# A change to a kernel

A Trainium2 kernel in raw Bass. Each change is traced through the code before it is run; then its result is given, and at the end why.

## The inputs

From the reference program:

~~~python
kernel_name = 'mk_seq_postln_d1_jaxref_r4_af8b33'
~~~

The reference program's inputs, by name, type and shape:

~~~text
L0_attn_x: float32 [8, 1024, 256]
L0_attn_Wq1: float32 [256, 256]
L0_attn_Wq2: float32 [256, 256]
L0_attn_Wk1: float32 [256, 256]
L0_attn_Wk2: float32 [256, 256]
L0_attn_Wv: float32 [512, 256]
L0_attn_Wc: float32 [256, 512]
L0_attn_gn_w: float32 [32]
L0_attn_gn_b: float32 [32]
L0_attn_gamma: float32 [32]
L0_attn_lq1: float32 [16, 1, 1]
L0_attn_lk1: float32 [16, 1, 1]
L0_attn_lq2: float32 [16, 1, 1]
L0_attn_lk2: float32 [16, 1, 1]
L0_ffn_wqkv: float32 [2, 256, 1536]
L0_ffn_q_scale: float32 [2, 64]
L0_ffn_k_scale: float32 [2, 64]
L0_ffn_wo: float32 [2, 512, 256]
L0_ffn_ln_g: float32 [2, 256]
L0_ffn_ln_b: float32 [2, 256]
L0_ffn_w1: float32 [2, 256, 1364]
L0_ffn_b1: float32 [2, 1364]
L0_ffn_w2: float32 [2, 682, 256]
L0_ffn_b2: float32 [2, 256]
~~~

## The kernel

This version passes the check below. Parts that the changes do not touch are left out, as marked.

~~~python
import math
from contextlib import ExitStack
import concourse.bass as bass
from concourse import mybir
F32 = mybir.dt.float32
BF16 = mybir.dt.bfloat16
ALU = mybir.AluOpType
ACT = mybir.ActivationFunctionType
AX_X = mybir.AxisListType.X
P = 128
EPS = 1e-5
NEG = -3.0e38
# ... lines 13 to 23 left out
LAYERS = 2
LHEADS = 8
LD = 64
WIN = 8
HID = 682
HB = 6
HP = -(-HID // HB)
NORM_SHIFT = 10
def done(n):
    return n + START
def sent(n):
    return 16 * n + START
# ... lines 36 to 44 left out
    for half in range(2):
# ... lines 46 to 63 left out
def program(nc, d, nb):
    with ExitStack() as ctx:
# ... lines 66 to 73 left out
        def sem(name):
            s = ctx.enter_context(nc.semaphore(name))
            counters.append(s)
            return s
        counters = []
        ps = ctx.enter_context(nc.psum_tensor("ps", [P, 8, 512], F32))
        psb = ps[:, :, :].bitcast(BF16)
        ones = sb("ones", [P, VC], F32)
        mean_w = sb("mean_w", [P, P], F32)
        eps_c = sb("eps_c", [P, 1], F32)
# ... lines 84 to 123 left out
        wqkv = sb("wqkv", [P, 2, 1536], F32)
        wo = sb("wo", [P, 4, 256], F32)
        w1 = sb("w1", [P, 2, 2, HB, HP], F32)
        w2 = sb("w2", [HP, HB, 256], F32)
        tabc = sb("tabc", [P, WIN, 4, LD], F32)
        tab = sb("tab", [P, WIN, 4, LD], F32)
        scl = sb("scl", [P, 4, LD], F32)
        lnp = sb("lnp", [P, 2, 2], F32)
        b1 = sb("b1", [HP, 2, HB], F32)
        b2 = sb("b2", [P, 2], F32)
        xin = sb("xin", [P, 2, 1024], F32)
        xs = sb("xs", [P, 2, 1025], F32)
        xm = sb("xm", [P, 2, 1025], F32)
# ... lines 137 to 151 left out
        ot = sb("ot", [P, 4, 1024], F32)
        cn = sb("cn", [P, 2, 1024], F32)
        sqf = sb("sqf", [P, 2, 512], F32)
        rlf = sb("rlf", [P, 512], F32)
        ge = sb("ge", [HP, 2, 512], F32)
        hh = sb("hh", [HP, 2, HB, 512], F32)
        xo = sb("xo", [P, 2, 1024], F32)
# ... lines 159 to 202 left out
        var_full = sem("var_full")
        lv_done = sem("lv_done")
        rs_done = sem("rs_done")
# ... lines 206 to 211 stand in the diff
        xs_ready = sem("xs_ready")
        xw_ready = sem("xw_ready")
        qk_full = sem("qk_full")
        v_full = sem("v_full")
        vt_done = sem("vt_done")
        sqw_done = sem("sqw_done")
# ... lines 218 to 222 left out
        ra_done = sem("ra_done")
# ... lines 224 to 227 left out
        tq_read = sem("tq_read")
        s_full = sem("s_full")
        s_read = sem("s_read")
# ... lines 231 to 234 left out
        t_read = sem("t_read")
        o_full = sem("o_full")
        o_read = sem("o_read")
        wo_full = sem("wo_full")
        xm_done = sem("xm_done")
        fm_full = sem("fm_full")
        fc_done = sem("fc_done")
        fs_done = sem("fs_done")
        fv_full = sem("fv_full")
        fl_done = sem("fl_done")
        fr_done = sem("fr_done")
        fn_done = sem("fn_done")
        hn_done = sem("hn_done")
        g_full = sem("g_full")
        a_full = sem("a_full")
        ge_done = sem("ge_done")
        hh_done = sem("hh_done")
        w2_full = sem("w2_full")
        xo_done = sem("xo_done")
        storedb = sem("storedb")
        z_ready = sem("z_ready")
        zsum_done = sem("zsum_done")
        storedc = sem("storedc")
        pe_passed = sem("pe_passed")
# ... lines 259 to 265 stand in the diff
            sp.dma_start(wqk[:], d["wqk"]).then_inc(w_ready, 16)
            sp.dma_start(wv[:], d["wv"]).then_inc(w_ready, 16)
            sp.dma_start(lam_in[:], d["lam"]).then_inc(w_ready, 16)
            sp.dma_start(gnp[:], d["gnp"]).then_inc(w_ready, 16)
            sp.dma_start(identf[:], d["identf"]).then_inc(w_ready, 16)
            sp.dma_start(wc[:], d["wc"]).then_inc(w_ready, 16)
            with sp.Fori(0, nb) as b:
                sp.wait_ge(z_done, done(b * 4))
                sp.dma_start(xt[:], d["x"][bass.ds(b, 1)].rearrange("a c p t -> p (a c) t")).then_inc(x_ready, 16)
                def operands(h):
                    u, c, p0 = h % UNROLL, h // 8, HS * (h % 8)
                    sp.wait_ge(low_done, done(b * 16 + 8 * c + 8))
                    sp.wait_ge(st_full, done((b * 16 + h - 3) * 16))
                    for s in range(6):
                        for t, parts, n in ((qt, Q_PARTS, 0), (kt, K_PARTS, 2)):
                            sp.dma_start(t[HS * s:HS * (s + 1), u, :, :],
# ... lines 282 to 288 left out
                def values_out(h):
# ... lines 290 to 293 left out
                    for a, t in ((0, ya), (1, yb)):
                        sp.dma_start(t[VC * (h % 4):VC * (h % 4 + 1), h // 4, :],
# ... lines 296 to 306 left out
                values_out(HEADS - 1)
                for half in range(2):
                    sp.wait_ge(norm_done, done(b * 2 + half + 1))
# ... lines 310 to 339 stand in the diff
                sp.dma_start(zc[:], d["sx"][bass.ds(b + LAYERS * nb, 1)].rearrange("a c p t -> p (a c) t")).then_inc(z_ready, 16)
                sp.dma_start(xin[:], d["sx"][bass.ds(b, 1)].rearrange("a c p t -> p (a c) t")).then_inc(z_ready, 16)
                for half in range(2):
                    sp.wait_ge(norm_done, done(nb * 2 + b * 2 + half + 1))
                    sp.dma_start(d["out"][bass.ds(b, 1), :, :, half * 512:half * 512 + 512].rearrange("a c p t -> p (a c) t"),
                                 zc[:, :, half * 512:half * 512 + 512]).then_inc(storedc, 16)
            sp.wait_ge(storedc, sent(nb * 2))
        @block.tensor
        def _(pe):
            pe.wait_ge(w_ready, sent(N_W))
            pe.wait_ge(const_ready, done(8))
            pe.wait_ge(ident_ready, done(1))
            def feature_norm(k, src, ready):
                for half in range(2):
                    ready(half)
                    for c in range(2):
                        mmi = pe.matmul(ps[:, 4 + half, :], mean_w[:], src[:, c, half * 512:half * 512 + 512],
                                        start=c == 0, stop=c == 1)
                    mmi.then_inc(mean_full, 1)
                for half in range(2):
                    pe.wait_ge(sq_done, done(k * 2 + half + 1))
                    for c in range(2):
                        mmi = pe.matmul(ps[:, 6 + half, :], mean_w[:], sq[:, c, :], start=c == 0, stop=c == 1)
                    mmi.then_inc(var_full, 1)
            with pe.Fori(0, nb) as b:
# ... lines 365 to 367 left out
                for s in range(QKV_SLOTS):
# ... lines 369 to 375 left out
                    for kc in range(2):
                        if 8 <= s < 16:
                            blk = s - 8
                            mmi = pe.matmul(ps[:, s % 4, :], xt[:, kc, blk * P:(blk + 1) * P], wv[:, kc, :],
                                            start=kc == 0, stop=kc == 1)
                        else:
                            c, n, half = k // 8, k % 8 // 2, k % 2
                            mmi = pe.matmul(ps[:, s % 4, :], wqk[:, kc, n, c, :], xt[:, kc, half * 512:half * 512 + 512],
# ... lines 384 to 398 left out
                def scores(g, u, kb, i):
                    if kb == 0 and i == 0:
                        pe.wait_ge(mrow_ready, sent(2 * g + 2))
                    pe.wait_ge(exp_done, done(g * 16 + 2 * kb + i - 1))
                    for half, lo, hi in halves(kb):
                        mmi = pe.matmul(ps[:, 2 * i + half, lo - half * 512:hi - half * 512],
                                        kt[0:KALL, u, i, kb * P:(kb + 1) * P], qt[0:KALL, u, i, lo:hi],
                                        start=True, stop=True)
                    mmi.then_inc(st_full, 1)
                def values(g, u, kb, n):
# ... lines 409 to 415 left out
                    for q in range(4):
                        i = q % 2
                        w = vs[:, u % 2, kb, i, :] if q < 2 else ones[:]
                        mmi = pe.matmul(ps[32 * q:32 * q + 32, 4 + half, lo - half * 512:hi - half * 512], w,
# ... lines 420 to 450 left out
                scores(h0, 0, 0, 0)
                scores(h0, 0, 0, 1)
                with pe.Fori(0, HEADS // UNROLL - 1) as j:
                    g0 = pe.snap(b * HEADS + j * UNROLL)
                    group(g0, pe.snap(g0 * SLOTS + AHEAD), False)
                g0 = pe.snap(b * HEADS + HEADS - UNROLL)
                group(g0, pe.snap(g0 * SLOTS + AHEAD), True)
                for n, (oc, half) in enumerate([(0, 0), (1, 0), (0, 1), (1, 1)]):
                    if n == 0:
                        pe.wait_ge(yn_done, done(b * 4 + 4))
                    for f in range(4):
                        mmi = pe.matmul(ps[:, n, :], wc[:, f, oc * P:(oc + 1) * P], ya[:, f, half * 512:half * 512 + 512],
                                        start=f == 0, stop=f == 3)
                    mmi.then_inc(out_full, 1)
                feature_norm(b, z, lambda half: pe.wait_ge(z_done, done(b * 4 + 2 * half + 2)))
            with pe.Fori(0, LAYERS) as l:
# ... lines 467 to 483 stand in the diff
                        pe.wait_ge(vt_done, done(W))
                        project(par, 2).then_inc(v_full, 1)
                    def transpose_qk(W, w):
                        pe.wait_ge(rot_done, done(W + 1))
                        pe.wait_ge(t_read, done(keys_slot(W, w)))
                        for hp in range(4):
                            mmi = pe.transpose(ps[:, 6, hp * P:(hp + 1) * P],
                                               rr[:, 1, 2 * hp:2 * hp + 2, :].rearrange("p h e -> p (h e)"), identf[:])
                        mmi.then_inc(t_full, 1)
                        pe.wait_ge(tq_read, done(W))
                        for hp in range(4):
                            mmi = pe.transpose(ps[:, 3, hp * P:(hp + 1) * P],
                                               rr[:, 0, 2 * hp:2 * hp + 2, :].rearrange("p h e -> p (h e)"), identf[:])
                        mmi.then_inc(tq_full, 1)
                    def scores(W, w, hp):
                        first = w == 0
                        if hp == 0:
                            pe.wait_ge(t_read, done(keys_slot(W, w) + 1))
                            pe.wait_ge(tq_read, done(W + 1))
                        pe.wait_ge(s_read, done(W * 4 + hp - 1))
                        n = P if first else 256
                        for q in range(2):
                            mmi = pe.matmul(ps[:, 4 + hp % 2, q * 256:q * 256 + n], qp[:, q, hp, :],
                                            kp[:, hp, :, :].rearrange("p a k -> p (a k)")[:, 0:n], start=True, stop=True)
                        mmi.then_inc(s_full, 1)
                    def transpose_p(W, w, hp):
                        slot = probs_slot(W, hp, w == WIN - 1)
                        pe.wait_ge(p_ready, done(W * 4 + hp + 1))
                        pe.wait_ge(t_read, done(slot))
                        for q in range(2):
                            for a in range(1 if w == 0 else 2):
                                mmi = pe.transpose(ps[:, 6, (2 * q + a) * P:(2 * q + a + 1) * P],
                                                   sm[:, hp % 2, q, a * P:(a + 1) * P], identf[:])
                        mmi.then_inc(t_full, 1)
                    def weigh(W, w, hp):
                        n = 1 if w == 0 else 2
                        if hp == 0:
                            pe.wait_ge(vt_done, done(W + 1))
                            pe.wait_ge(o_read, done(W))
                        pe.wait_ge(t_read, done(probs_slot(W, hp, w == WIN - 1) + 1))
                        for a in range(n):
                            for q in range(2):
                                mmi = pe.matmul(ps[64 * q:64 * q + 64, 7, hp * P:(hp + 1) * P],
# ... lines 527 to 533 stand in the diff
                        scores(W, w, 2)
                        weigh(W, w, 0)
# ... lines 536 to 541 stand in the diff
                        if more:
                            transpose_qk(W + 1, w + 1)
                        weigh(W, w, 2)
# ... lines 545 to 605 stand in the diff
        def _(act):
            act.wait_ge(w_ready, sent(N_W))
# ... lines 608 to 610 left out
            def feature_norm(k, src):
                for half in range(2):
                    act.wait_ge(cen_done, done(k * 2 + half + 1))
                    act.wait_ge(var_full, done(k * 2 + half))
                    act.activation(sq[:, :, :], src[:, :, half * 512:half * 512 + 512], ACT.Square).then_inc(sq_done, 1)
                    act.wait_ge(var_full, done(k * 2 + half + 1))
                    act.wait_ge(norm_done, done(k * 2 + half))
                    act.activation(rl[:, :], ps[:, 6 + half, :], ACT.Ln, bias=eps_c[:, 0:1]).then_inc(lv_done, 1)
                    act.wait_ge(lv_done, done(k * 2 + half + 1))
                    act.activation(rl[:, :], rl[:, :], ACT.Exp, scale=-0.5).then_inc(rs_done, 1)
            act.preload_act_table_set("natural_log_exp_and_others")
            with act.Fori(0, nb) as b:
# ... lines 623 to 672 left out
                with act.Fori(1, HEADS // UNROLL) as j:
                    group(act.snap(b * HEADS + j * UNROLL), False, False)
                g = act.snap(b * HEADS + HEADS - 1)
# ... lines 676 to 678 left out
                act.activation(gl[:, :], mv[:, :, 1], ACT.Ln, bias=eps_c[:, 0:1]).then_inc(gl_done, 1)
                act.wait_ge(gl_done, done(b + 1))
                act.activation(gl[:, :], gl[:, :], ACT.Exp, scale=-0.5).then_inc(gr_done, 1)
                feature_norm(b, z)
# ... lines 683 to 691 stand in the diff
                    def inverse_norms(W):
                        act.wait_ge(ssc_done, done(W + 1))
                        act.activation(lnn[:, :], rn[:, :], ACT.Ln).then_inc(lnq_done, 1)
                        act.wait_ge(lnq_done, done(W + 1))
                        act.wait_ge(rot_done, done(W))
                        act.activation(rn2[:, :], lnn[:, :], ACT.Exp, scale=-0.5).then_inc(rn_done, 1)
                    def values(W, par):
                        act.wait_ge(v_full, done(W + 1))
                        act.wait_ge(o_full, done(W * 4))
                        act.activation(vt[:, par, :], ps[:, 2, :], ACT.Copy).then_inc(vt_done, 1)
                    def place_qk(W, w):
                        act.wait_ge(t_full, done(keys_slot(W, w) + 1))
                        act.activation(kp[:, :, w % 2, :], ps[:, 6, :].rearrange("p (a k) -> p a k", a=4), ACT.Copy).then_inc(t_read, 1)
                        act.wait_ge(tq_full, done(W + 1))
                        for q in range(2):
                            rows = slice(64 * q, 64 * q + 64)
                            i = act.activation(qp[rows, q, :, :], ps[rows, 3, :].rearrange("p (a k) -> p a k", a=4), ACT.Copy)
                        i.then_inc(tq_read, 1)
                    def exps(W, w, hp):
                        act.wait_ge(s_read, done(W * 4 + hp + 1))
                        n = P if w == 0 else 256
                        for q in range(2):
                            i = act.activation(sm[:, hp % 2, q, 0:n], sm[:, hp % 2, q, 0:n], ACT.Exp, scale=-1.0,
                                               bias=mxw[:, hp, q:q + 1], accum_out=sumw[:, hp, q:q + 1])
                        i.then_inc(e_done, 1)
                    def place_p(W, w, hp):
                        act.wait_ge(t_full, done(probs_slot(W, hp, w == WIN - 1) + 1))
                        act.wait_ge(o_full, done(W * 4 + hp - 1))
                        n = 1 if w == 0 else 2
# ... lines 721 to 727 stand in the diff
                        values(W, w % 2)
                        place_p(W, w, 0)
                        exps(W, w, 2)
                        place_p(W, w, 1)
                        if w < WIN - 2:
                            squares(W + 2)
                        place_p(W, w, 2)
# ... lines 735 to 775 stand in the diff
        @block.vector
        def _(dve):
            dve.memset(mc[:, :, :, :], NEG).then_inc(const_ready, 1)
            dve.memset(kt[96:128, :, :, :], -1.0).then_inc(const_ready, 1)
            dve.wait_ge(w_ready, sent(N_W))
# ... lines 781 to 783 left out
            dve.tensor_scalar(lam_t[:, :, :], lam_t[:, :, :], 1.0, None, ALU.add).then_inc(lam_ready, 1)
# ... lines 785 to 787 left out
            dve.tensor_tensor(lam_t[:, 0, :], lam_t[:, 1, :], lam_t[:, 0, :], ALU.subtract).then_inc(lam_ready, 1)
            dve.wait_ge(lam_ready, done(5))
            dve.tensor_scalar(nlam[:, :, :], lam_t[:, 0, :].unsqueeze(2).broadcast_to([P, HEADS, VC]),
                              -LAMBDA_INIT, None, ALU.add).then_inc(lam_ready, 1)
# ... lines 792 to 807 left out
            with dve.Fori(0, nb) as b:
# ... lines 809 to 816 left out
                def piece(g, k, slot, parity):
                    r, c0, w, diag = PIECES[k % 12]
                    i, bank = k // 12, bank_of(parity)
# ... lines 820 to 893 left out
                dve.tensor_scalar(gb[:, :], gb[:, :], -1.0, gsc[:, 1:2], ALU.mult, ALU.add).then_inc(gb_done, 1)
                dve.wait_ge(gb_done, done(b + 1))
                for j in range(4):
                    dve.tensor_scalar(ya[:, j, :], ya[:, j, :], ga[:, j:j + 1], gb[:, j:j + 1],
                                      ALU.mult, ALU.add).then_inc(yn_done, 1)
                for n, (oc, half) in enumerate([(0, 0), (1, 0), (0, 1), (1, 1)]):
                    dve.wait_ge(out_full, done(b * 4 + n + 1))
                    dve.tensor_tensor(z[:, oc, half * 512:half * 512 + 512], ps[:, n, :],
                                      xt[:, oc, half * 512:half * 512 + 512], ALU.add).then_inc(z_done, 1)
                feature_norm(b, z)
# ... lines 904 to 917 stand in the diff
                        dve.reduce_sum(rn[:, :], sqw[:, :].rearrange("p (h e) -> p h e", e=LD), AX_X).then_inc(ssq_done, 1)
                        dve.wait_ge(ssq_done, done(W + 1))
                        dve.tensor_scalar(rn[:, :], rn[:, :], 1e-24, float(2 ** (2 * NORM_SHIFT)),
                                          ALU.max, ALU.mult).then_inc(ssc_done, 1)
                    def rotate(w, W, k):
                        src = ps[:, 0:2, :].rearrange("p a (h e) -> p a h e", e=LD)
                        t = tab[:, bass.ds(w, 1), :, :].rearrange("p w (a s) e -> p (w a) s e", s=2)
                        if k == 0:
                            dve.wait_ge(rsum_done, done(W))
                            dve.wait_ge(sqw_done, done(W + 1))
                            dve.tensor_tensor(ra[:, :, :, :], src, t[:, :, 0:1, :].broadcast_to([P, 2, LHEADS, LD]),
                                              ALU.mult).then_inc(ra_done, 1)
                        else:
                            if k == 1:
                                dve.wait_ge(tq_full, done(W))
                            lo, frm = (0, 32) if k == 1 else (32, 0)
                            dve.tensor_tensor(rr[:, :, :, lo:lo + 32], src[:, :, :, frm:frm + 32],
                                              t[:, :, 1:2, lo:lo + 32].broadcast_to([P, 2, LHEADS, 32]),
                                              ALU.mult).then_inc(ra_done, 1)
                    def largest(W, w, hp):
                        dve.wait_ge(s_full, done(W * 4 + hp + 1))
                        dve.wait_ge(t_full, done(W * 5 + (-1, 1, 2, 3)[hp]))
                        dve.sem_inc(dve_passed, 1)
                        n = P if w == 0 else 256
                        for q in range(2):
                            i = dve.tensor_tensor_reduce(out=sm[:, hp % 2, q, 0:n], in0=ps[:, 4 + hp % 2, q * 256:q * 256 + n],
                                                         in1=window[:, w % 2, 0:n], scale=-1.0, scalar=-NEG,
                                                         op0=ALU.add, op1=ALU.min, accum_out=mxw[:, hp, q:q + 1])
                        i.then_inc(s_read, 1)
                    def normalise(W, w, hp):
                        dve.wait_ge(e_done, done(W * 4 + hp + 1))
                        dve.reciprocal(sumw[:, hp, :], sumw[:, hp, :]).then_inc(rc_done, 1)
                        dve.wait_ge(rc_done, done(W * 4 + hp + 1))
                        n = P if w == 0 else 256
# ... lines 952 to 958 stand in the diff
                        largest(W, w, 2)
                        normalise(W, w, 2)
# ... lines 961 to 1018 stand in the diff
                feature_norm(b + nb, zc)
        @block.gpsimd
        def _(pool):
# ... lines 1022 to 1024 left out
            pool.memset(mean_w[:], 1.0 / 256).then_inc(const_ready, 1)
            pool.memset(eps_c[:], EPS).then_inc(const_ready, 1)
# ... lines 1027 to 1032 left out
            with pool.Fori(0, nb) as b:
# ... lines 1034 to 1078 left out
            with pool.Fori(0, LAYERS) as l:
                with pool.Fori(0, nb) as b:
                    W0 = pool.snap((l * nb + b) * WIN)
# ... lines 1082 to 1123 left out
    half = np.arange(0, LD, 2, dtype=f)
# ... lines 1125 to 1141 left out
    nb = f["attn_x"].shape[0]
# ... lines 1143 to 1155 left out
    w1 = f["ffn_w1"].reshape(LAYERS, 2, P, 2, HID)
    w1 = np.pad(w1, [(0, 0)] * 4 + [(0, pad)])
    out["w1"] = flat(w1.reshape(LAYERS, 2, P, 2, HB, HP).transpose(0, 2, 1, 3, 4, 5))
    w2 = np.pad(f["ffn_w2"], [(0, 0), (0, pad), (0, 0)])
    out["w2"] = flat(w2.reshape(LAYERS, HB, HP, 256).transpose(0, 2, 1, 3))
    b1 = np.pad(f["ffn_b1"].reshape(LAYERS, 2, HID), [(0, 0), (0, 0), (0, pad)])
# ... lines 1162 to 1166 left out
    scl = np.stack([qs, np.roll(qs, 32, 1), ks, np.roll(ks, 32, 1)], 1)
# ... lines 1168 to 1178 left out
    nb = laid["x"].shape[0]
# ... lines 1180 to 1184 left out
    d["sx"] = nc.dram_tensor("between_phases", (nb * (LAYERS + 1), 2, P, 1024), _mybir.dt.float32, kind="Internal").ap()
# ... lines 1186 to 1189 left out
~~~

## The check

Each version is built for the chip and then run in the instruction-level simulator with its race detector on. The run must end, and the outputs must be finite and agree with the reference within bounds. A version can fail by a data race, a semaphore race, a deadlock, NaN or inf, wrong values, a read of memory that it has not written, or a refusal by the build. The simulator fills memory that was never written with NaN and refuses most reads of bytes that still belong to an earlier tile.

## Change 1, to the kernel above

~~~diff
--- before.py
+++ after.py
@@ -206,6 +206,8 @@
         norm_done = sem("norm_done")
         stored = sem("stored")
         wl_ready = sem("wl_ready")
+        wf_ready = sem("wf_ready")
+        tab_ready = sem("tab_ready")
         k2_ready = sem("k2_ready")
         tab_done = sem("tab_done")
         xin_ready = sem("xin_ready")
@@ -259,7 +261,8 @@
         dve_passed = sem("dve_passed")
         pool_passed = sem("pool_passed")
         N_W = 6
-        N_L = 9
+        N_L = 2
+        N_F = 6
         block = ctx.enter_context(nc.Block())
         @block.sync
         def _(sp):
@@ -310,30 +313,42 @@
                     sp.dma_start(d["sx"][bass.ds(b, 1), :, :, half * 512:half * 512 + 512].rearrange("a c p t -> p (a c) t"),
                                  z[:, :, half * 512:half * 512 + 512]).then_inc(stored, 16)
             sp.wait_ge(stored, sent(nb * 2))
-            with sp.Fori(0, LAYERS) as l:
-                sp.wait_ge(storedb, sent(l * (nb * 2)))
-                for t, name in ((wqkv, "wqkv"), (tabc, "tabc"), (scl, "scl"), (wo, "wo"), (w1, "w1"), (w2, "w2"),
-                                (lnp, "lnp"), (b1, "b1"), (b2, "b2")):
-                    src = d[name] if name == "tabc" else d[name][bass.ds(l, 1)].rearrange("a p n -> p (a n)")
-                    if name != "tabc" and len(t.shape) > 2:
-                        axes = "ijkm"[:len(t.shape) - 1]
-                        src = src.rearrange(f"p ({' '.join(axes)}) -> p {' '.join(axes)}", **dict(zip(axes[1:], t.shape[2:])))
-                    sp.dma_start(t[:], src).then_inc(wl_ready, 16)
-                def load(b):
-                    lb = l * nb + b
-                    sp.wait_ge(xs_ready, done(lb))
-                    sp.dma_start(xin[:], d["sx"][bass.ds(lb, 1)].rearrange("a c p t -> p (a c) t")).then_inc(xin_ready, 16)
-                def store(b):
-                    lb = l * nb + b
-                    for half in range(2):
-                        sp.wait_ge(xo_done, done(lb * 4 + 2 * half + 2))
-                        sp.dma_start(d["sx"][bass.ds(lb + nb, 1), :, :, half * 512:half * 512 + 512].rearrange("a c p t -> p (a c) t"),
-                                     xo[:, :, half * 512:half * 512 + 512]).then_inc(storedb, 16)
-                load(0)
+            sp.dma_start(tabc[:], d["tabc"]).then_inc(tab_ready, 16)
+            def weights(l, tiles, signal):
+                for t, name in tiles:
+                    axes = " ".join("ijkm"[:len(t.shape) - 1])
+                    sizes = {x: n for x, n in zip("jkm", t.shape[2:])}
+                    src = d[name][bass.ds(l, 1)].rearrange("a p n -> p (a n)").rearrange(f"p ({axes}) -> p {axes}", **sizes)
+                    sp.dma_start(t[:], src).then_inc(signal, 16)
+            attention_tiles = ((wqkv, "wqkv"), (scl, "scl"))
+            ffn_tiles = ((wo, "wo"), (w1, "w1"), (w2, "w2"), (lnp, "lnp"), (b1, "b1"), (b2, "b2"))
+            def load(lb):
+                sp.wait_ge(xs_ready, done(lb))
+                sp.wait_ge(storedb, sent(lb * 2 - 3))
+                sp.dma_start(xin[:], d["sx"][bass.ds(lb, 1)].rearrange("a c p t -> p (a c) t")).then_inc(xin_ready, 16)
+            def store(lb):
+                for half in range(2):
+                    sp.wait_ge(xo_done, done(lb * 4 + 2 * half + 2))
+                    sp.dma_start(d["sx"][bass.ds(lb + nb, 1), :, :, half * 512:half * 512 + 512].rearrange("a c p t -> p (a c) t"),
+                                 xo[:, :, half * 512:half * 512 + 512]).then_inc(storedb, 16)
+            def layer(l, more):
                 with sp.Fori(0, nb - 1) as b:
-                    load(b + 1)
-                    store(b)
-                store(nb - 1)
+                    load(l * nb + b + 1)
+                    store(l * nb + b)
+                if more:
+                    sp.wait_ge(v_full, done((l + 1) * nb * WIN))
+                    sp.wait_ge(ra_done, done((l + 1) * nb * WIN * 3))
+                    weights(l + 1, attention_tiles, wl_ready)
+                    load((l + 1) * nb)
+                store(l * nb + nb - 1)
+                if more:
+                    weights(l + 1, ffn_tiles, wf_ready)
+            weights(0, attention_tiles, wl_ready)
+            load(0)
+            weights(0, ffn_tiles, wf_ready)
+            with sp.Fori(0, LAYERS - 1) as l:
+                layer(l, True)
+            layer(LAYERS - 1, False)
             sp.wait_ge(storedb, sent(LAYERS * nb * 2))
             with sp.Fori(0, nb) as b:
                 sp.wait_ge(storedc, sent(b * 2))
@@ -467,17 +482,18 @@
                 pe.wait_ge(k2_ready, done(5))
                 pe.wait_ge(wl_ready, sent((l + 1) * N_L))
                 pe.sem_inc(pe_passed, 1)
-                with pe.Fori(0, nb) as b:
-                    lb = pe.snap(l * nb + b)
+                if True:
                     def project(par, n):
                         for kc in range(2):
                             mmi = pe.matmul(ps[:, n, :], xw[:, par, kc, :], wqkv[:, kc, n * 512:n * 512 + 512],
                                             start=kc == 0, stop=kc == 1)
                         return mmi
-                    def queries_keys(W, par):
+                    def queries_keys(W, par, at=2, before=0):
                         pe.wait_ge(xw_ready, done(W + 1))
-                        pe.wait_ge(ra_done, done(W * 3))
-                        pe.wait_ge(sqw_done, done(W))
+                        if at < 2:
+                            pe.wait_ge(hh_done, done(before * 12))
+                        else:
+                            pe.wait_ge(ra_done, done(W * 3))
                         project(par, 0)
                         project(par, 1).then_inc(qk_full, 1)
                     def values(W, par):
@@ -527,7 +543,7 @@
                                                 vt[:, a, (2 * hp + q) * LD:(2 * hp + q + 1) * LD],
                                                 ptw[:, hp % 2, 2 * q + a, :], start=a == 0, stop=a == n - 1)
                         mmi.then_inc(o_full, 1)
-                    def attend(W, w):
+                    def attend(W, w, lb=None):
                         par, more = w % 2, w < WIN - 1
                         values(W, par)
                         transpose_p(W, w, 0)
@@ -536,6 +552,10 @@
                         transpose_p(W, w, 1)
                         if w < WIN - 2:
                             queries_keys(W + 2, par)
+                        elif w == WIN - 2:
+                            attention_out(lb, 0, 0)
+                        else:
+                            mean(lb, 0, 0)
                         scores(W, w, 3)
                         weigh(W, w, 1)
                         transpose_p(W, w, 2)
@@ -545,61 +565,97 @@
                         transpose_p(W, w, 3)
                         if more:
                             scores(W + 1, w + 1, 0)
+                        else:
+                            variance(lb, 0, 1)
                         weigh(W, w, 3)
                         if more:
                             scores(W + 1, w + 1, 1)
-                    W0 = pe.snap(lb * WIN)
-                    queries_keys(W0, 0)
-                    queries_keys(W0 + 1, 1)
-                    transpose_qk(W0, 0)
-                    scores(W0, 0, 0)
-                    scores(W0, 0, 1)
-                    attend(W0, 0)
-                    with pe.Fori(0, 2) as j:
-                        W1 = pe.snap(W0 + j * 2 + 1)
-                        attend(W1, 1)
-                        attend(W1 + 1, 2)
-                    for w in (5, 6, 7):
-                        attend(W0 + w, w)
-                    for n, (oc, half) in enumerate([(0, 0), (1, 0), (0, 1), (1, 1)]):
-                        if n == 0:
-                            pe.wait_ge(o_read, done(W0 + WIN))
-                            pe.wait_ge(tq_read, done(W0 + WIN))
-                        for f in range(4):
-                            mmi = pe.matmul(ps[:, n, :], wo[:, f, oc * P:(oc + 1) * P], ot[:, f, half * 512:half * 512 + 512],
-                                            start=f == 0, stop=f == 3)
-                        mmi.then_inc(wo_full, 1)
-                    for half in range(2):
+                    def attention_out(lb, half, bank):
+                        pe.wait_ge(wf_ready, sent((l + 1) * N_F))
+                        pe.wait_ge(o_read, done(lb * WIN + 4 * half + 4))
+                        if half == 0:
+                            pe.wait_ge(ra_done, done((lb + 1) * WIN * 3))
+                        else:
+                            pe.wait_ge(t_read, done((lb + 1) * WIN * 5))
+                        for oc in range(2):
+                            for f in range(4):
+                                mmi = pe.matmul(ps[:, bank + oc, :], wo[:, f, oc * P:(oc + 1) * P],
+                                                ot[:, f, half * 512:half * 512 + 512], start=f == 0, stop=f == 3)
+                            mmi.then_inc(wo_full, 1)
+                    def mean(lb, half, bank):
                         pe.wait_ge(xm_done, done(lb * 4 + 2 * half + 2))
+                        if half:
+                            pe.wait_ge(s_read, done((lb + 1) * WIN * 4))
                         for kc in range(2):
-                            mmi = pe.matmul(ps[:, 4 + half, :], mean_w[:],
+                            mmi = pe.matmul(ps[:, bank, :], mean_w[:],
                                             xm[:, kc, 1 - kc + half * 512:1 - kc + half * 512 + 512],
                                             start=kc == 0, stop=kc == 1)
                         mmi.then_inc(fm_full, 1)
-                    for half in range(2):
+                    def variance(lb, half, bank):
                         pe.wait_ge(fs_done, done(lb * 2 + half + 1))
                         for kc in range(2):
-                            mmi = pe.matmul(ps[:, 6 + half, :], mean_w[:], sqf[:, kc, :], start=kc == 0, stop=kc == 1)
+                            mmi = pe.matmul(ps[:, bank, :], mean_w[:], sqf[:, kc, :], start=kc == 0, stop=kc == 1)
                         mmi.then_inc(fv_full, 1)
-                    for half in range(2):
-                        pe.wait_ge(hn_done, done(lb * 4 + 2 * half + 2))
-                        for j in range(HB):
-                            k = half * HB + j
-                            for a, (full, free) in enumerate(((a_full, hh_done), (g_full, ge_done))):
-                                if k >= 2:
-                                    pe.wait_ge(free, done(lb * 12 + k - 1))
-                                for kc in range(2):
-                                    mmi = pe.matmul(ps[0:HP, 2 * a + k % 2, :], w1[:, kc, a, j, :],
-                                                    cn[:, kc, half * 512:half * 512 + 512], start=kc == 0, stop=kc == 1)
-                                mmi.then_inc(full, 1)
-                    for half in range(2):
+                    def hidden(lb, k):
+                        half, j = k // HB, k % HB
+                        if j == 0:
+                            pe.wait_ge(hn_done, done(lb * 4 + 2 * half + 2))
+                        if k == 0:
+                            pe.wait_ge(vt_done, done((lb + 1) * WIN))
+                            pe.wait_ge(tq_read, done((lb + 1) * WIN))
+                        for a, (full, free) in enumerate(((a_full, hh_done), (g_full, ge_done))):
+                            if k >= 2:
+                                pe.wait_ge(free, done(lb * 12 + k - 1))
+                            for kc in range(2):
+                                mmi = pe.matmul(ps[0:HP, 2 * a + k % 2, :], w1[:, kc, a, j, :],
+                                                cn[:, kc, half * 512:half * 512 + 512], start=kc == 0, stop=kc == 1)
+                            mmi.then_inc(full, 1)
+                    def ffn_out(lb, half):
                         pe.wait_ge(hh_done, done(lb * 12 + (half + 1) * HB))
                         for oc in range(2):
                             for j in range(HB):
                                 mmi = pe.matmul(ps[:, 4 + 2 * half + oc, :], w2[:, j, oc * P:(oc + 1) * P], hh[:, half, j, :],
                                                 start=j == 0, stop=j == HB - 1)
                             mmi.then_inc(w2_full, 1)
-                    pe.wait_ge(xo_done, done(lb * 4 + 4))
+                    def start_1(lb):
+                        queries_keys(lb * WIN, 0, 0, lb)
+                    def start_2(lb):
+                        W0 = lb * WIN
+                        pe.wait_ge(ra_done, done(W0 * 3 + 3))
+                        queries_keys(W0 + 1, 1, 1, lb)
+                        pe.wait_ge(xo_done, done(lb * 4))
+                        transpose_qk(W0, 0)
+                        scores(W0, 0, 0)
+                        scores(W0, 0, 1)
+                    def sequence(lb, more):
+                        W0 = pe.snap(lb * WIN)
+                        attend(W0, 0)
+                        with pe.Fori(0, 2) as j:
+                            W1 = pe.snap(W0 + j * 2 + 1)
+                            attend(W1, 1)
+                            attend(W1 + 1, 2)
+                        for w in (5, 6, 7):
+                            attend(W0 + w, w, lb)
+                        hidden(lb, 0)
+                        hidden(lb, 1)
+                        attention_out(lb, 1, 6)
+                        hidden(lb, 2)
+                        mean(lb, 1, 4)
+                        hidden(lb, 3)
+                        variance(lb, 1, 5)
+                        for k in range(4, 2 * HB):
+                            hidden(lb, k)
+                        ffn_out(lb, 0)
+                        if more:
+                            start_1(lb + 1)
+                        ffn_out(lb, 1)
+                        if more:
+                            start_2(lb + 1)
+                    start_1(l * nb)
+                    start_2(l * nb)
+                    with pe.Fori(0, nb - 1) as b:
+                        sequence(pe.snap(l * nb + b), True)
+                    sequence(pe.snap(l * nb + (nb - 1)), False)
             with pe.Fori(0, nb) as b:
                 feature_norm(b + nb, zc, lambda half: pe.wait_ge(zsum_done, done(b + 1)))
         @block.scalar
@@ -683,9 +739,8 @@
             with act.Fori(0, LAYERS) as l:
                 act.wait_ge(wl_ready, sent((l + 1) * N_L))
                 act.wait_ge(k2_ready, done(5))
-                with act.Fori(0, nb) as b:
-                    act.preload_act_table_set("natural_log_exp_and_others")
-                    lb = act.snap(l * nb + b)
+                act.preload_act_table_set("natural_log_exp_and_others")
+                if True:
                     def squares(W):
                         act.wait_ge(qk_full, done(W + 1))
                         act.activation(sqw[:, :], ps[:, 0:2, :].rearrange("p a q -> p (a q)"), ACT.Square).then_inc(sqw_done, 1)
@@ -721,7 +776,7 @@
                         act.activation(ptw[:, hp % 2, :, :].rearrange("p (q a) k -> p q a k", q=2)[:, :, 0:n, :],
                                        ps[:, 6, :].rearrange("p (q a k) -> p q a k", q=2, a=2)[:, :, 0:n, :],
                                        ACT.Copy).then_inc(t_read, 1)
-                    def attend(W, w):
+                    def attend(W, w, lb=None):
                         more = w < WIN - 1
                         exps(W, w, 0)
                         exps(W, w, 1)
@@ -735,41 +790,66 @@
                         exps(W, w, 3)
                         if more:
                             place_qk(W + 1, w + 1)
+                        else:
+                            squared_deviations(lb, 0)
                         place_p(W, w, 3)
                         if w < WIN - 2:
                             inverse_norms(W + 2)
-                    W0 = act.snap(lb * WIN)
-                    squares(W0)
-                    inverse_norms(W0)
-                    squares(W0 + 1)
-                    place_qk(W0, 0)
-                    inverse_norms(W0 + 1)
-                    attend(W0, 0)
-                    with act.Fori(0, 2) as j:
-                        W1 = act.snap(W0 + j * 2 + 1)
-                        attend(W1, 1)
-                        attend(W1 + 1, 2)
-                    for w in (5, 6, 7):
-                        attend(W0 + w, w)
-                    for half in range(2):
+                    def squared_deviations(lb, half):
                         act.wait_ge(fc_done, done(lb * 4 + 2 * half + 2))
-                        if half:
-                            act.wait_ge(fv_full, done(lb * 2 + half))
+                        act.wait_ge(fv_full, done(lb * 2 + half))
                         act.activation(sqf[:, :, :], cn[:, :, half * 512:half * 512 + 512], ACT.Square).then_inc(fs_done, 1)
+                    def inverse_deviation(lb, half, bank):
                         act.wait_ge(fv_full, done(lb * 2 + half + 1))
-                        if half:
-                            act.wait_ge(fn_done, done(lb * 2 + half))
-                        act.activation(rlf[:, :], ps[:, 6 + half, :], ACT.Ln, bias=eps_c[:, 0:1]).then_inc(fl_done, 1)
+                        act.wait_ge(fn_done, done(lb * 2 + half))
+                        act.activation(rlf[:, :], ps[:, bank, :], ACT.Ln, bias=eps_c[:, 0:1]).then_inc(fl_done, 1)
                         act.wait_ge(fl_done, done(lb * 2 + half + 1))
                         act.activation(rlf[:, :], rlf[:, :], ACT.Exp, scale=-0.5).then_inc(fr_done, 1)
+                    def scale_bias(lb, half):
                         act.wait_ge(fn_done, done(lb * 2 + half + 1))
                         for kc in range(2):
                             act.activation(cn[:, kc, half * 512:half * 512 + 512], cn[:, kc, half * 512:half * 512 + 512],
                                            ACT.Identity, scale=lnp[:, 0, kc:kc + 1], bias=lnp[:, 1, kc:kc + 1]).then_inc(hn_done, 1)
-                    for k in range(2 * HB):
+                    def gate(lb, k):
                         act.wait_ge(g_full, done(lb * 12 + k + 1))
                         act.wait_ge(hh_done, done(lb * 12 + k - 1))
-                        act.activation(ge[:, k % 2, :], ps[0:HP, 2 + k % 2, :], ACT.Gelu, bias=b1[:, 1, k % HB:k % HB + 1]).then_inc(ge_done, 1)
+                        act.activation(ge[:, k % 2, :], ps[0:HP, 2 + k % 2, :], ACT.Gelu,
+                                       bias=b1[:, 1, k % HB:k % HB + 1]).then_inc(ge_done, 1)
+                    def start(lb):
+                        W0 = lb * WIN
+                        squares(W0)
+                        inverse_norms(W0)
+                        squares(W0 + 1)
+                        place_qk(W0, 0)
+                        inverse_norms(W0 + 1)
+                    def sequence(lb, more):
+                        W0 = act.snap(lb * WIN)
+                        attend(W0, 0)
+                        with act.Fori(0, 2) as j:
+                            W1 = act.snap(W0 + j * 2 + 1)
+                            attend(W1, 1)
+                            attend(W1 + 1, 2)
+                        for w in (5, 6, 7):
+                            attend(W0 + w, w, lb)
+                        act.wait_ge(wf_ready, sent((l + 1) * N_F))
+                        inverse_deviation(lb, 0, 1)
+                        scale_bias(lb, 0)
+                        gate(lb, 0)
+                        gate(lb, 1)
+                        gate(lb, 2)
+                        squared_deviations(lb, 1)
+                        gate(lb, 3)
+                        inverse_deviation(lb, 1, 5)
+                        scale_bias(lb, 1)
+                        for k in range(4, 2 * HB):
+                            gate(lb, k)
+                        act.preload_act_table_set("natural_log_exp_and_others")
+                        if more:
+                            start(lb + 1)
+                    start(l * nb)
+                    with act.Fori(0, nb - 1) as b:
+                        sequence(act.snap(l * nb + b), True)
+                    sequence(act.snap(l * nb + (nb - 1)), False)
             act.preload_act_table_set("natural_log_exp_and_others")
             with act.Fori(0, nb) as b:
                 feature_norm(b + nb, zc)
@@ -904,14 +984,13 @@
             with dve.Fori(0, LAYERS) as l:
                 dve.wait_ge(wl_ready, sent((l + 1) * N_L))
                 dve.wait_ge(k2_ready, done(5))
+                dve.wait_ge(tab_ready, sent(1))
                 dve.tensor_tensor(tab[:, :, :, :].rearrange("p w a e -> p w (a e)"), tabc[:, :, :, :].rearrange("p w a e -> p w (a e)"),
                                   scl[:, :, :].rearrange("p a e -> p (a e)").unsqueeze(1).broadcast_to([P, WIN, 4 * LD]),
                                   ALU.mult).then_inc(tab_done, 1)
                 dve.wait_ge(tab_done, done(l + 1))
                 dve.sem_inc(dve_passed, 1)
-                with dve.Fori(0, nb) as b:
-                    lb = dve.snap(l * nb + b)
-                    W0 = dve.snap(lb * WIN)
+                if True:
                     def norms(W):
                         dve.wait_ge(sqw_done, done(W + 1))
                         dve.wait_ge(rot_done, done(W))
@@ -952,7 +1031,7 @@
                         for q in range(2):
                             i = dve.tensor_scalar(sm[:, hp % 2, q, 0:n], sm[:, hp % 2, q, 0:n], sumw[:, hp, q:q + 1], None, ALU.mult)
                         i.then_inc(p_ready, 1)
-                    def attend(W, w, at):
+                    def attend(W, w, at, lb=None):
                         largest(W, w, 1)
                         normalise(W, w, 0)
                         normalise(W, w, 1)
@@ -961,58 +1040,90 @@
                         largest(W, w, 3)
                         if w < WIN - 2:
                             norms(W + 2)
+                        if w == WIN - 1:
+                            centre(lb, 0, 0)
                         normalise(W, w, 3)
                         if w < WIN - 2:
                             for k in range(3):
                                 rotate(at + 2, W + 2, k)
+                        elif w == WIN - 2:
+                            residual(lb, 0, 0)
                         if w < WIN - 1:
                             largest(W + 1, w + 1, 0)
                         dve.wait_ge(o_full, done(W * 4 + 4))
                         dve.tensor_copy(ot[:, :, bass.ds(at * P, P)], ps[:, 7, :].rearrange("p (a q) -> p a q", a=4)).then_inc(o_read, 1)
-                    for k in range(3):
-                        rotate(0, W0, k)
-                    norms(W0)
-                    rotate(1, W0 + 1, 0)
-                    norms(W0 + 1)
-                    rotate(1, W0 + 1, 1)
-                    rotate(1, W0 + 1, 2)
-                    largest(W0, 0, 0)
-                    attend(W0, 0, 0)
-                    with dve.Fori(0, 2) as j:
-                        odd = dve.snap(j * 2 + 1)
-                        W1 = dve.snap(W0 + odd)
-                        attend(W1, 1, odd)
-                        attend(W1 + 1, 2, odd + 1)
-                    for w in (5, 6, 7):
-                        attend(W0 + w, w, w)
-                    for n, (oc, half) in enumerate([(0, 0), (1, 0), (0, 1), (1, 1)]):
-                        dve.wait_ge(wo_full, done(lb * 4 + n + 1))
-                        xh = xs[:, oc, 1 + half * 512:1 + half * 512 + 512]
-                        dve.tensor_tensor(xm[:, oc, 1 + half * 512:1 + half * 512 + 512], ps[:, n, :], xh, ALU.add).then_inc(xm_done, 1)
-                    dve.wait_ge(xm_done, done(lb * 4 + 4))
-                    for half in range(2):
+                    def residual(lb, half, bank):
+                        for oc in range(2):
+                            at = slice(1 + half * 512, 1 + half * 512 + 512)
+                            dve.wait_ge(wo_full, done(lb * 4 + 2 * half + oc + 1))
+                            dve.tensor_tensor(xm[:, oc, at], ps[:, bank + oc, :], xs[:, oc, at], ALU.add).then_inc(xm_done, 1)
+                    def centre(lb, half, bank):
+                        dve.wait_ge(xm_done, done(lb * 4 + 2 * half + 2))
                         dve.wait_ge(fm_full, done(lb * 2 + half + 1))
                         for kc in range(2):
                             dve.tensor_tensor(cn[:, kc, half * 512:half * 512 + 512],
                                               xm[:, kc, 1 - kc + half * 512:1 - kc + half * 512 + 512],
-                                              ps[:, 4 + half, :], ALU.subtract).then_inc(fc_done, 1)
-                    for half in range(2):
+                                              ps[:, bank, :], ALU.subtract).then_inc(fc_done, 1)
+                    def divide(lb, half):
                         ch = cn[:, :, half * 512:half * 512 + 512]
                         dve.wait_ge(fr_done, done(lb * 2 + half + 1))
                         dve.tensor_tensor(ch, ch, rlf[:, :].unsqueeze(1).broadcast_to([P, 2, 512]), ALU.mult).then_inc(fn_done, 1)
-                    for k in range(2 * HB):
+                    def gated(lb, k):
                         dve.wait_ge(a_full, done(lb * 12 + k + 1))
                         dve.wait_ge(ge_done, done(lb * 12 + k + 1))
                         dve.scalar_tensor_tensor(hh[:, k // HB, k % HB, :], ps[0:HP, k % 2, :], b1[:, 0, k % HB:k % HB + 1],
                                                  ge[:, k % 2, :], ALU.add, ALU.mult).then_inc(hh_done, 1)
-                    dve.wait_ge(storedb, sent(lb * 2))
-                    for half in range(2):
+                    def output(lb, half):
+                        dve.wait_ge(storedb, sent(lb * 2))
                         for oc in range(2):
                             dve.wait_ge(w2_full, done(lb * 4 + half * 2 + oc + 1))
                             dve.scalar_tensor_tensor(xo[:, oc, half * 512:half * 512 + 512], ps[:, 4 + 2 * half + oc, :],
                                                      b2[:, oc:oc + 1], xm[:, oc, 1 + half * 512:1 + half * 512 + 512],
                                                      ALU.add, ALU.add).then_inc(xo_done, 1)
-                    dve.wait_ge(xo_done, done(lb * 4 + 4))
+                    def start_1(lb):
+                        for k in range(3):
+                            rotate(0, lb * WIN, k)
+                        norms(lb * WIN)
+                    def start_2(lb):
+                        W0 = lb * WIN
+                        rotate(1, W0 + 1, 0)
+                        norms(W0 + 1)
+                        rotate(1, W0 + 1, 1)
+                        rotate(1, W0 + 1, 2)
+                        largest(W0, 0, 0)
+                    def sequence(lb, more):
+                        W0 = dve.snap(lb * WIN)
+                        attend(W0, 0, 0)
+                        with dve.Fori(0, 2) as j:
+                            odd = dve.snap(j * 2 + 1)
+                            W1 = dve.snap(W0 + odd)
+                            attend(W1, 1, odd)
+                            attend(W1 + 1, 2, odd + 1)
+                        for w in (5, 6, 7):
+                            attend(W0 + w, w, w, lb)
+                        divide(lb, 0)
+                        gated(lb, 0)
+                        gated(lb, 1)
+                        residual(lb, 1, 6)
+                        gated(lb, 2)
+                        centre(lb, 1, 4)
+                        gated(lb, 3)
+                        divide(lb, 1)
+                        for k in range(4, 2 * HB):
+                            gated(lb, k)
+                        output(lb, 0)
+                        if more:
+                            start_1(lb + 1)
+                        output(lb, 1)
+                        if more:
+                            start_2(lb + 1)
+                        else:
+                            dve.wait_ge(xo_done, done(lb * 4 + 4))
+                    start_1(l * nb)
+                    start_2(l * nb)
+                    with dve.Fori(0, nb - 1) as b:
+                        sequence(dve.snap(l * nb + b), True)
+                    sequence(dve.snap(l * nb + (nb - 1)), False)
             with dve.Fori(0, nb) as b:
                 dve.wait_ge(z_ready, sent(b * 2 + 2))
                 dve.tensor_tensor(zc[:], zc[:], xin[:], ALU.add).then_inc(zsum_done, 1)
~~~

### Trace

1. The diff, in order.
- Semaphores: `wf_ready` and `tab_ready` are added; `N_L` goes 9 to 2, `N_F` is 6.
- Sync: `tabc` loads once. Attention weights and FFN weights get separate signals. `load` now waits on `xs_ready` and `storedb, sent(lb * 2 - 3)`. The next layer's first load moves ahead of the current layer's last store.
- Tensor: `queries_keys` waits change. The FFN is cut into helpers using banks 0, 1, 4, 5, 6, 7 and merged with attention and the next sequence's start.
- Scalar: matching helpers, with a table preload before the layers and after the gates.
- Vector: `tab_ready` wait, then `residual`, `centre`, `divide`, `gated`, `output`, and `start_1`/`start_2`.

2. Weight tiles. `wl_ready` receives two DMAs per layer, and the readers wait `sent((l + 1) * 2)`, which is every DMA issued. The reload of `wqkv` waits for `v_full` and `ra_done` at the layer's end; every projection precedes the last `v_full` on the in-order matmul stream. `scl` is read before `tab_done`, which precedes all rotations, so `ra_done` covers it. `tabc` stays resident under a single 16. Closed.

3. FFN tiles. Six DMAs on `wf_ready`; PE and Scalar wait `sent((l + 1) * N_F)`. Does Vector read `b1` and `b2` without it? `gated` waits `a_full`, which PE raises after its own `wf_ready` wait in `attention_out`. The reload follows the last `store`, whose `xo_done` wait of `lb * 4 + 4` follows all readers of `w2`, `b1` and `b2`; `wo`, `w1` and `lnp` are finished through `hh_done`. Ordered.

4. Banks 0 to 3. At w=6, `attention_out(lb, 0, 0)` writes banks 0 and 1 after `ra_done, done((lb + 1) * WIN * 3)`. The squares also read them, but `rotate` with k=0 waits `sqw_done` before its `ra_done`, so the removed `sqw_done` wait is covered. `mean(lb, 0, 0)` waits for both residual reads through `xm_done`. `variance(lb, 0, 1)` follows through `fs_done`. `hidden(lb, 0)` waits `hn_done`, after the `centre` read and the Ln read, plus `vt_done` and `tq_read` for banks 2 and 3. For the next sequence, `start_1` waits `hh_done, done(before * 12)`; with lb+1=1 that is all 12 gated reads. These hold.

5. Banks 4 to 7. `attention_out(lb, 1, 6)` waits `t_read` 40 per sequence and `o_read` 8, which frees banks 6 and 7. `mean(lb, 1, 4)` waits all 32 `s_read`, freeing 4 and 5. `ffn_out(lb, 0)` writes 4 and 5 after `hh_done` 6, and PE has passed `hn_done` for half 1, which covers the reads of banks 4, 5, 6 and 7. `start_2` waits `xo_done, done(lb * 4)` before bank 6 and the score banks. The order is sound.

6. Cross-engine cycle? On PE: hidden 0, 1, output half 1, hidden 2, mean, hidden 3, variance. On Vector: gated 0, 1, residual, gated 2, centre, gated 3, divide. On Scalar: gate 0, 1, 2, squared deviations, gate 3, inverse deviation. Hidden 3 needs `hh_done` 2, already produced; gate 3 needs only `hh_done` 2. Each wait points backwards. `sqf` half 0 at lb waits `fv_full, done(lb * 2)`, the previous sequence's last. No cycle is visible. The pool lines are left out, so the `xs` refill is not judged.

7. DRAM buffer `sx` and `storedb`. `load(lb)` reads `sx[lb]`; `store(lb)` writes `sx[lb + nb]` in two halves, each raising `storedb` by 16. The old code waited `sent(l * (nb * 2))` at a layer start, every store issued. Which stores precede `load(lb)` on the sync queue now? In `layer`, `load(l * nb + b + 1)` precedes `store(l * nb + b)`, and the next layer's first load precedes the last store. So stores 0 to lb-2 are issued, which is 2*lb-2 DMAs. The wait asks for 2*lb-3.

8. First trips. lb=0: `sent(-3)`, nothing issued, met at once. lb=1: `sent(-1)`, met at once. lb=2: `sent(1)`, with both halves of `store(0)` issued, worth 32. lb=3: `sent(3)` against four issued. The last load stands the same way, one short of what is issued.

9. Can another line fix which increment meets it? Vector's `output(lb)` waits `storedb, sent(lb * 2)`. Before the stores of lb-2 are issued, `output(lb - 2)` has seen 2*lb-4 complete. So at `load(lb)` exactly two DMAs can be in flight, indices 2*lb-3 and 2*lb-2, and the threshold lies one above the settled count. The next drained wait is in `output(lb - 1)`, later in the sequence; `v_full`, `ra_done` and `xs_ready` say nothing about a store having landed. The Trainium skill's DMA page says completion is not first-in first-out per issuing engine, and that two DMAs in flight sharing one semaphore can fill each other's count. Either half, or a mixture of both, can meet this wait. Nothing closes it.

10. What does the wait protect? `sx[lb]` for a second-layer load is written by `store(lb - nb)`, complete at 2*(lb-nb)+2. With nb=2, `load(2)` needs both halves of `store(0)`, count 2, and waits for 1: the read of `sx[2]` could then overlap the write of its second half. With nb of 3 or more the count suffices for the data. The value of nb is set by `nb = laid["x"].shape[0]`. The ambiguous wait is there for any nb of at least 2.

11. Other `storedb` waits: Vector's `sent(lb * 2)` and the final `sent(LAYERS * nb * 2)` match all stores that can be issued by then, so `sent(lb * 2 - 3)` stands alone in asking for part of the outstanding set.

12. Weighing. Banks, weights and engine order hold in the printed lines. The fault met first is the `storedb` wait in `load`, first live at lb=2, which two unordered DMA completions can satisfy; a data race on `sx` may follow behind it if nb is 2. The forecast is a semaphore race, with a data race as the next likeliest report.

Verdict before the run: it fails with a semaphore race (chance of passing: 13 in 100).

### Result

The version failed with a semaphore race.

~~~text
SemaphoreRace: SP (I-11941) waits for semaphore $200 storedb >= 80, which can be met by SP (I-707) (incremented it to 80) and also by SP (I-715) (incremented it to 96): on hardware the wait may pass after either.
~~~

## Trying a fix

Steps 7 to 9 found it. The message's 80 is likely `sent(1)`, so `START` 64: `load(2)` takes either half of `store(0)`, the increments to 80 and 96. The wait must count all `2*lb-2` issued stores; waiting in `load` keeps the early issue.

~~~diff
--- before.py
+++ after.py
@@ -325,5 +325,5 @@
             def load(lb):
                 sp.wait_ge(xs_ready, done(lb))
-                sp.wait_ge(storedb, sent(lb * 2 - 3))
+                sp.wait_ge(storedb, sent(lb * 2 - 2))
                 sp.dma_start(xin[:], d["sx"][bass.ds(lb, 1)].rearrange("a c p t -> p (a c) t")).then_inc(xin_ready, 16)
             def store(lb):
~~~

Each `load(lb)` follows the issue of stores 0 to lb-2 and precedes store lb-1, also at the layer turn. The new count therefore needs every issued increment, and later ones come after the wait. No cycle arises, since the issued stores already have their data. For two sequences it also covers both halves of `store(0)`. The remaining risk is a hidden fault in the merged schedule, above all the omitted Pool lines that refill `xs`. Chance of passing: 77 in 100.

The patched version passed the check.

The run confirms that `sent(lb * 2 - 2)` closes the race; the patched version was not run on a chip. The patch cures the fault. It gives up the overlap of `load(lb)` with the last half of `store(lb - 2)` and keeps the early load otherwise. The values given for `START` and `load(2)` are guesses at left-out lines, as is the Pool refill of `xs`. No other printed wait needs mending. The try's "must count all" is too strict: `sent(lb * 2 - 4)` would be unambiguous too, since `output(lb - 2)` has seen those increments before the other two DMAs are issued. It would cover the data only with `nb` of 3 or more, whereas the patch covers it with `nb` of 2 as well.

## Why change 1 failed

The rule among DMA increments on one semaphore is that an increment which a wait does not count must be ordered after the wait or after the increments that the wait counts. The message reports a wait that breaks it: either of two unordered store completions can meet it. The Trainium skill's DMA page gives the reason: completion is not FIFO per issuing engine. Before the change, `sp.wait_ge(storedb, sent(l * (nb * 2)))` at each layer start covered all stores issued. With `nb` of 3 or more, the settled count already covers the data `load` reads.

The trace in hindsight. The forecast was right, and step 9 decided it. Step 1 misstates two details without effect on the verdict: `hidden` writes `ps[0:HP, 2 * a + k % 2, :]`, so the FFN helpers use banks 2 and 3 as well (step 4 counts them), and the first table preload on Scalar stands inside `with act.Fori(0, LAYERS) as l:`, once per layer and not before the layers. Step 11 is false: "match all stores that can be issued by then". `output(lb, 1)` repeats the wait for `sent(lb * 2)` after `output(lb, 0)` has raised `xo_done` far enough for the first half of `store(lb)`, so 2*lb+1 can be issued. That increment is ordered after those the wait counts, because the same wait in `output(lb, 0)` has already passed, so it is harmless. The patched version passed, which supports steps 2 to 6. Step 10's data race at `nb` of 2 does not arise in this kernel, since `L0_attn_x` is [8, 1024, 256] and `nb` is 8; in the patched version the raised threshold would cover it as well. Step 6 left the pool lines unjudged.

To carry over. For a wait on a semaphore that several DMAs share, count the DMAs that can be issued before the wait passes and those already settled. A threshold strictly between the two counts is ambiguous unless the completions that it leaves out are ordered after those that it counts.
